# Reshaping the first mixing matmul of the four-layer conditional residual kernel, with the semaphore counts that follow it

A Trainium2 kernel in raw Bass, reviewed for correctness before it was run.

## The reference

~~~python
import numpy as np
import jax
import jax.numpy as jnp
def _softmax(x, axis=-1):
    return jax.nn.softmax(x, axis=axis)
def _gelu(x):
    return jax.nn.gelu(x, approximate=True)
def _silu(x):
    return jax.nn.silu(x)
def _sigmoid(x):
    return jax.nn.sigmoid(x)
def _layernorm(x, axis=-1, eps=1e-05):
    m = jnp.mean(x, axis=axis, keepdims=True)
    v = jnp.var(x, axis=axis, keepdims=True)
    return (x - m) / jnp.sqrt(v + eps)
def _scatter_add(tgt, idx, src, axis=0):
    return tgt.at[idx].add(src)
def _segment_sum(src, seg, n):
    return jax.ops.segment_sum(src, seg, n)
kernel_name = 'mk_cond_resid_d4_seqx_r2_4183fe'
def setup_inputs(seed: int=0):
    np.random.seed(seed)
    _w = jnp.asarray
    def _rec_inputs():
        import jax
        import jax.numpy as jnp
        _rk = jax.random.key(seed)
        x = -0.000125 + 0.9999 * jax.random.normal(jax.random.fold_in(_rk, 1), (128, 128, 2048), jnp.float32)
        _lenS = 128 - jax.random.randint(jax.random.fold_in(_rk, 7), (128,), 0, max(1, 128 // 4) + 1, jnp.int32)
        _lenS2 = 128 - jax.random.randint(jax.random.fold_in(_rk, 8), (128,), 0, max(1, 128 // 4) + 1, jnp.int32)
        cond_128 = 0.0061147 + 1.02565 * jax.random.normal(jax.random.fold_in(_rk, 11), (128, 128), jnp.float32)
        fside_S_0 = -0.022604 + 0.987366 * jax.random.normal(jax.random.fold_in(_rk, 12), (128,), jnp.float32)
        return (x, cond_128, fside_S_0)
    x, cond_128, fside_S_0 = _rec_inputs()
    def _L0_cond_setup():
        import jax, jax.numpy as jnp
        import numpy as np
        K = 8
        T = 1.0
        D_EMBD = 128
        IN_C = 128
        OUT_C = 128
        BS = 32
        H = 2048
        HID = 128
        key = jax.random.key(seed)
        ks = jax.random.split(key, 10)
        s = lambda fan_in: 1.0 / np.sqrt(fan_in)
        return {'x': jax.random.normal(ks[0], (BS, IN_C, H), dtype=jnp.float32), 'embedding': jax.random.normal(ks[1], (BS, D_EMBD), dtype=jnp.float32), 'W0': jax.random.normal(ks[2], (D_EMBD, HID), dtype=jnp.float32) * s(D_EMBD), 'b0': jnp.zeros((HID,), dtype=jnp.float32), 'W1': jax.random.normal(ks[3], (HID, HID), dtype=jnp.float32) * s(HID), 'b1': jnp.zeros((HID,), dtype=jnp.float32), 'W2': jax.random.normal(ks[4], (HID, K), dtype=jnp.float32) * s(HID), 'b2': jnp.zeros((K,), dtype=jnp.float32), 'weight': jax.random.normal(ks[5], (K, OUT_C, IN_C, 1), dtype=jnp.float32) * s(IN_C), 'bias_k': jax.random.normal(ks[6], (K, OUT_C), dtype=jnp.float32) * 0.1}
    _L0_cond_all = _L0_cond_setup()
    _L0_cond_in = {k: v for k, v in _L0_cond_all.items() if k in ('W0', 'b0', 'W1', 'b1', 'W2', 'b2', 'weight', 'bias_k')}
    del _L0_cond_all
    def _L1_cond_setup():
        import jax, jax.numpy as jnp
        import numpy as np
        from jax import lax
        N, C_IN, L = (32, 128, 2048)
        C_OUT, K, GROUPS = (128, 9, 4)
        C_DIM, PAD, STRIDE = (128, 4, 1)
        key = jax.random.key(seed)
        k1, k2, k3, k4, k5 = jax.random.split(key, 5)
        x = jax.random.normal(k1, (N, C_IN, L), dtype=jnp.float32)
        c = jax.random.normal(k2, (N, C_DIM), dtype=jnp.float32)
        weight = jax.random.normal(k3, (C_OUT, C_IN // GROUPS, K), dtype=jnp.float32)
        c_weight = jax.random.normal(k4, (C_OUT, C_DIM), dtype=jnp.float32)
        bias = jax.random.normal(k5, (C_OUT,), dtype=jnp.float32)
        return {'x': x, 'c': c, 'weight': weight, 'c_weight': c_weight, 'bias': bias}
    _L1_cond_all = _L1_cond_setup()
    _L1_cond_in = {k: v for k, v in _L1_cond_all.items() if k in ('weight', 'c_weight')}
    del _L1_cond_all
    def _L2_cond_setup():
        import jax, jax.numpy as jnp
        import numpy as np
        K = 8
        T = 1.0
        D_EMBD = 128
        IN_C = 128
        OUT_C = 128
        BS = 32
        H = 2048
        HID = 128
        key = jax.random.key(seed)
        ks = jax.random.split(key, 10)
        s = lambda fan_in: 1.0 / np.sqrt(fan_in)
        return {'x': jax.random.normal(ks[0], (BS, IN_C, H), dtype=jnp.float32), 'embedding': jax.random.normal(ks[1], (BS, D_EMBD), dtype=jnp.float32), 'W0': jax.random.normal(ks[2], (D_EMBD, HID), dtype=jnp.float32) * s(D_EMBD), 'b0': jnp.zeros((HID,), dtype=jnp.float32), 'W1': jax.random.normal(ks[3], (HID, HID), dtype=jnp.float32) * s(HID), 'b1': jnp.zeros((HID,), dtype=jnp.float32), 'W2': jax.random.normal(ks[4], (HID, K), dtype=jnp.float32) * s(HID), 'b2': jnp.zeros((K,), dtype=jnp.float32), 'weight': jax.random.normal(ks[5], (K, OUT_C, IN_C, 1), dtype=jnp.float32) * s(IN_C), 'bias_k': jax.random.normal(ks[6], (K, OUT_C), dtype=jnp.float32) * 0.1}
    _L2_cond_all = _L2_cond_setup()
    _L2_cond_in = {k: v for k, v in _L2_cond_all.items() if k in ('W0', 'b0', 'W1', 'b1', 'W2', 'b2', 'weight', 'bias_k')}
    del _L2_cond_all
    def _L3_cond_setup():
        import jax, jax.numpy as jnp
        import numpy as np
        from jax import lax
        N, C_IN, L = (32, 128, 2048)
        C_OUT, K, GROUPS = (128, 9, 4)
        C_DIM, PAD, STRIDE = (128, 4, 1)
        key = jax.random.key(seed)
        k1, k2, k3, k4, k5 = jax.random.split(key, 5)
        x = jax.random.normal(k1, (N, C_IN, L), dtype=jnp.float32)
        c = jax.random.normal(k2, (N, C_DIM), dtype=jnp.float32)
        weight = jax.random.normal(k3, (C_OUT, C_IN // GROUPS, K), dtype=jnp.float32)
        c_weight = jax.random.normal(k4, (C_OUT, C_DIM), dtype=jnp.float32)
        bias = jax.random.normal(k5, (C_OUT,), dtype=jnp.float32)
        return {'x': x, 'c': c, 'weight': weight, 'c_weight': c_weight, 'bias': bias}
    _L3_cond_all = _L3_cond_setup()
    _L3_cond_in = {k: v for k, v in _L3_cond_all.items() if k in ('weight', 'c_weight')}
    del _L3_cond_all
    return {'x': x, 'cond_128': cond_128, 'fside_S_0': fside_S_0, 'L0_cond_W0': _L0_cond_in['W0'], 'L0_cond_b0': _L0_cond_in['b0'], 'L0_cond_W1': _L0_cond_in['W1'], 'L0_cond_b1': _L0_cond_in['b1'], 'L0_cond_W2': _L0_cond_in['W2'], 'L0_cond_b2': _L0_cond_in['b2'], 'L0_cond_weight': _L0_cond_in['weight'], 'L0_cond_bias_k': _L0_cond_in['bias_k'], 'L1_cond_weight': _L1_cond_in['weight'], 'L1_cond_c_weight': _L1_cond_in['c_weight'], 'L2_cond_W0': _L2_cond_in['W0'], 'L2_cond_b0': _L2_cond_in['b0'], 'L2_cond_W1': _L2_cond_in['W1'], 'L2_cond_b1': _L2_cond_in['b1'], 'L2_cond_W2': _L2_cond_in['W2'], 'L2_cond_b2': _L2_cond_in['b2'], 'L2_cond_weight': _L2_cond_in['weight'], 'L2_cond_bias_k': _L2_cond_in['bias_k'], 'L3_cond_weight': _L3_cond_in['weight'], 'L3_cond_c_weight': _L3_cond_in['c_weight']}
def reference(x, cond_128, fside_S_0, L0_cond_W0, L0_cond_b0, L0_cond_W1, L0_cond_b1, L0_cond_W2, L0_cond_b2, L0_cond_weight, L0_cond_bias_k, L1_cond_weight, L1_cond_c_weight, L2_cond_W0, L2_cond_b0, L2_cond_W1, L2_cond_b1, L2_cond_W2, L2_cond_b2, L2_cond_weight, L2_cond_bias_k, L3_cond_weight, L3_cond_c_weight):
    import jax
    import jax.numpy as jnp
    def _L0_cond_ref(x, embedding, W0, b0, W1, b1, W2, b2, weight, bias_k):
        import jax, jax.numpy as jnp
        import numpy as np
        K = 8
        T = 1.0
        D_EMBD = 128
        IN_C = 128
        OUT_C = 128
        BS = 32
        H = 2048
        HID = 128
        h = jax.nn.gelu(embedding @ W0 + b0, approximate=False)
        h = jax.nn.gelu(h @ W1 + b1, approximate=False)
        att = jax.nn.softmax((h @ W2 + b2) / T, axis=-1)
        agg_w = jnp.einsum('bk,koi->boi', att, weight[..., 0])
        agg_b = att @ bias_k
        out = jnp.einsum('boi,bih->boh', agg_w, x) + agg_b[:, :, None]
        return out
    def _L1_cond_ref(x, c, weight, c_weight, bias):
        import jax, jax.numpy as jnp
        import numpy as np
        from jax import lax
        N, C_IN, L = (32, 128, 2048)
        C_OUT, K, GROUPS = (128, 9, 4)
        C_DIM, PAD, STRIDE = (128, 4, 1)
        out = lax.conv_general_dilated(x, weight, window_strides=(STRIDE,), padding=[(PAD, PAD)], dimension_numbers=('NCH', 'OIH', 'NCH'), feature_group_count=GROUPS)
        ctx = jnp.einsum('nd,od->no', c, c_weight)
        out = out + ctx[:, :, None] + bias[None, :, None]
        return out
    def _L2_cond_ref(x, embedding, W0, b0, W1, b1, W2, b2, weight, bias_k):
        import jax, jax.numpy as jnp
        import numpy as np
        K = 8
        T = 1.0
        D_EMBD = 128
        IN_C = 128
        OUT_C = 128
        BS = 32
        H = 2048
        HID = 128
        h = jax.nn.gelu(embedding @ W0 + b0, approximate=False)
        h = jax.nn.gelu(h @ W1 + b1, approximate=False)
        att = jax.nn.softmax((h @ W2 + b2) / T, axis=-1)
        agg_w = jnp.einsum('bk,koi->boi', att, weight[..., 0])
        agg_b = att @ bias_k
        out = jnp.einsum('boi,bih->boh', agg_w, x) + agg_b[:, :, None]
        return out
    def _L3_cond_ref(x, c, weight, c_weight, bias):
        import jax, jax.numpy as jnp
        import numpy as np
        from jax import lax
        N, C_IN, L = (32, 128, 2048)
        C_OUT, K, GROUPS = (128, 9, 4)
        C_DIM, PAD, STRIDE = (128, 4, 1)
        out = lax.conv_general_dilated(x, weight, window_strides=(STRIDE,), padding=[(PAD, PAD)], dimension_numbers=('NCH', 'OIH', 'NCH'), feature_group_count=GROUPS)
        ctx = jnp.einsum('nd,od->no', c, c_weight)
        out = out + ctx[:, :, None] + bias[None, :, None]
        return out
    x = x + _L0_cond_ref(x, cond_128, L0_cond_W0, L0_cond_b0, L0_cond_W1, L0_cond_b1, L0_cond_W2, L0_cond_b2, L0_cond_weight, L0_cond_bias_k)
    x = x + _L1_cond_ref(x, cond_128, L1_cond_weight, L1_cond_c_weight, fside_S_0)
    x = x + _L2_cond_ref(x, cond_128, L2_cond_W0, L2_cond_b0, L2_cond_W1, L2_cond_b1, L2_cond_W2, L2_cond_b2, L2_cond_weight, L2_cond_bias_k)
    x = x + _L3_cond_ref(x, cond_128, L3_cond_weight, L3_cond_c_weight, fside_S_0)
    return x
_drawn_inputs = setup_inputs
def setup_inputs(seed=0):
    import zlib
    import numpy as np
    out = dict(_drawn_inputs(seed))
    spreads = {'L0_cond_b0': (0.0, 0.762),
     'L0_cond_b1': (0.0, 0.431),
     'L0_cond_b2': (0.0, 0.413),
     'L2_cond_b0': (0.0, 0.591),
     'L2_cond_b1': (0.0, 0.324),
     'L2_cond_b2': (0.0, 0.396)}
    factors = {'L2_cond_bias_k': 36.347}
    for name, (base, spread) in spreads.items():
        noise = np.random.default_rng([zlib.crc32(name.encode()), seed]).standard_normal(out[name].shape)
        drawn = base * np.exp(spread * noise) if base else spread * noise
        out[name] = jnp.asarray(drawn.astype(out[name].dtype))
    for name, factor in factors.items():
        out[name] = (out[name] * factor).astype(out[name].dtype)
    return out
~~~

## The kernel before

This version failed with a data race:

~~~text
PsumBankConflict: PSUM bank conflict (core 0): PE WRITE(ps) and the earlier PE WRITE(ps) both use PSUM bank 2, partitions 0-31, and nothing orders them: the earlier instruction is PE instruction #317 and engine PE is only synchronized with PE instructions through #210. PSUM collision: two Tensor Engine matmuls from different row tiles (stationary operands at SBUF partitions 32 and 0, tiling mode 32x64) write the same PSUM bank quadrant (partitions 0-63 and 0-63) without ordering. The PE array runs different row tiles of one tiling mode concurrently; on trn2 this is NRT error 1004 (PSUM_COLLISION) at 4 or more fp32 columns per matmul and silently wrong sums at 1-2 columns. Order the two with a semaphore wait, or put them on different banks. (neuron-cc's scheduler fences such pairs, in a pass concourse does not run; Tile serializes the accesses to each PSUM bank.)
Prior Instruction I-645 :  PE Matmult wait:S[full_set2]>=3 out=[dt.float32@ps_set+1024:[[4096, 64], [1, 512]]] in=[dt.float32@x_t_set+66560:[[2048, 32], [1, 512]], dt.float32@m_sum0_set+4096:[[128, 32], [1, 64]]] start_tensor_calc=True stop_tensor_calc=False tile_size=(32, 64) tile_position=(32, 0) 
Current Instruction I-653 :  PE Matmult out=[dt.float32@ps_set+1024:[[4096, 64], [1, 512]]] in=[dt.float32@x_t_set+1024:[[2048, 32], [1, 512]], dt.float32@m_sum0_set:[[128, 32], [1, 64]]] start_tensor_calc=False stop_tensor_calc=False tile_size=(32, 64) tile_position=(0, 0) 
~~~

~~~python
import concourse.bass as bass
from concourse import mybir
from contextlib import ExitStack
def build_cond_resid(nc, x, small, mix_w, mix_b, conv_w, consts, scratch, out):
    fp32 = mybir.dt.float32
    f32r = mybir.dt.float32r
    ALU = mybir.AluOpType
    ACT = mybir.ActivationFunctionType
    AX_X = mybir.AxisListType.X
    B, C, T = x.shape
    PH = 4
    G = 4
    CG = C // G
    N = T // PH
    OFF = 3
    K = mix_b.shape[0]
    NL = 4
    HALO = N + 2
    SHIFTS = OFF * PH
    HIGH, LOW = 0, 1
    DENSE = range(PH - 1, SHIFTS - PH + 1)
    WIDE = (((1, 0, 2), (10, 2, 2)), ((2, 0, 2), (9, 2, 2)))
    NARROW = (((0, 0, 1), (9, 1, 1), (2, 2, 1), (11, 3, 1)),)
    MIXES, CONVS = (0, 2), (1, 3)
    FIRST = 5 * 128 + 4 + 4 * K
    COLUMN, WIDTH = (0, 1, G + 1, G + 2), (1, G, 1, G)
    ctx = ExitStack()
    with ctx:
        def sb(name, shape, dt=fp32):
            return ctx.enter_context(nc.sbuf_tensor(name, shape, dt))
        def sem(name):
            return ctx.enter_context(nc.semaphore(name))
        x_t = sb("x_t", [128, G, N])
        y1 = sb("y1", [128, 2, PH, HALO], f32r)
        y1_full = sb("y1_full", [128, PH, HALO])
        y2 = sb("y2", [128, 2, G, N], f32r)
        y3 = sb("y3", [128, 2, PH, HALO], f32r)
        y3_full = sb("y3_full", [128, PH, HALO])
        y2_full = sb("y2_full", [128, N])
        o_ph = sb("o_ph", [128, G, N])
        o_ch = sb("o_ch", [128, PH, N])
        o_t = sb("o_t", [128, T])
        mix_sb = {l: sb(f"mix_sb{l}", [128, C, K + 1]) for l in MIXES}
        prod = {l: sb(f"prod{l}", [128, C, K + 1]) for l in MIXES}
        m_sum = {l: sb(f"m_sum{l}", [128, C]) for l in MIXES}
        m_own = sb("m_own", [128, 2, C], f32r)
        m_parts = sb("m_parts", [128, G, 2, C], f32r)
        bias = [sb(f"bias{l}", [128, WIDTH[l]]) for l in range(NL)]
        conv_raw = {l: sb(f"conv_raw{l}", [128, SHIFTS * 128]) for l in CONVS}
        conv_parts = {l: sb(f"conv_parts{l}", [128, 2, len(DENSE), 128], f32r) for l in CONVS}
        bias_table = sb("bias_table", [128, B, sum(WIDTH)])
        att_table = sb("att_table", [128, B, len(MIXES), K + 1])
        att_first = sb("att_first", [128, len(MIXES), K + 1])
        ps = ctx.enter_context(nc.psum_tensor("ps", [128, 8, N], fp32))
        consts_sb = sb("consts_sb", [128, 160])
        ident = consts_sb[:, 0:128]
        ident_g = consts_sb[:, 128:160]
        def flat(tile, pattern):
            return tile[:].rearrange(f"lane {pattern} -> lane ({pattern})")
        room = sb("room", [128, small.shape[1]])
        taken = [0]
        def part_of(shape):
            width = 1
            for n in shape[1:]:
                width *= n
            first = taken[0]
            taken[0] += width
            view = room[0:shape[0], first:first + width]
            names = "abcd"[:len(shape) - 1]
            return view if len(shape) == 2 else view.rearrange(
                f"p ({' '.join(names)}) -> p {' '.join(names)}", **dict(zip(names, shape[1:])))
        emb_sb = part_of([128, B])
        mlp_w_sb = part_of([128, 4, 128])
        mlp_b_sb = part_of([128, 4])
        w2_sb = part_of([128, 2, K])
        b2_sb = part_of([128, 2, K])
        assert taken[0] == FIRST
        ctx_w_sb = part_of([128, 2, G, 128])
        side_sb = part_of([128, G])
        assert taken[0] == small.shape[1]
        mix_b_sb = sb("mix_b_sb", [K, 2, 128])
        hidden0 = sb("hidden0", [128, 2, B])
        hidden1 = sb("hidden1", [128, 2, B])
        att_sb = sb("att_sb", [128, 2, K])
        att_t = sb("att_t", [K, 2, B])
        logits = sb("logits", [128, 2, K])
        expo = sb("expo", [128, 2, K])
        top, neg_max, total, inv = (sb(n, [128, 2]) for n in ("top", "neg_max", "total", "inv"))
        spare = sb("spare", [128, 1])
        first_in, ctx_in, mix_b_in = sem("first_in"), sem("ctx_in"), sem("mix_b_in")
        mix_in = {l: sem(f"mix_in{l}") for l in MIXES}
        conv_in = {l: sem(f"conv_in{l}") for l in CONVS}
        hid0_mm, ctx_mm, hid1_mm = sem("hid0_mm"), sem("ctx_mm"), sem("hid1_mm")
        logit_mm, att_mm, att_t_mm, mix_b_mm = sem("logit_mm"), sem("att_mm"), sem("att_t_mm"), sem("mix_b_mm")
        hid0_set, hid1_set, expo_set = sem("hid0_set"), sem("hid1_set"), sem("expo_set")
        conv_high_set, mix_b_read = sem("conv_high_set"), sem("mix_b_read")
        table_act, table_dve = sem("table_act"), sem("table_dve")
        dve_chain = sem("dve_chain")
        logits_set, ctx_read, att_set = sem("logits_set"), sem("ctx_read"), sem("att_set")
        att_t_set = sem("att_t_set")
        conv_ident_set, conv_set = sem("conv_ident_set"), sem("conv_set")
        scaled = {l: sem(f"scaled{l}") for l in MIXES}
        summed = {l: sem(f"summed{l}") for l in MIXES}
        own_high, own_set, stored = sem("own_high"), sem("own_set"), sem("stored")
        att_first_mm, att_first_set = sem("att_first_mm"), sem("att_first_set")
        filler_set = sem("filler_set")
        spare_set, ones_set, zeros_set = sem("spare_set"), sem("ones_set"), sem("zeros_set")
        x_in = sem("x_in")
        m_in = sem("m_in")
        shuffled = [sem(f"shuffled{p}") for p in range(PH)]
        out_done = sem("out_done")
        mm = [sem(f"mm{l}") for l in range(NL)]
        full_set = [sem(f"full_set{l}") for l in range(3)]
        high_set = [sem(f"high_set{l}") for l in range(3)]
        low_set = [sem(f"low_set{l}") for l in range(3)]
        phases_set = sem("phases_set")
        in_time_set = sem("in_time_set")
        regroup_mm = sem("regroup_mm")
        last_set = [sem(f"last_set{q}") for q in range(G)]
        bias_set = [sem(f"bias_set{l}") for l in range(NL)]
        def steps(step):
            for i in range(3):
                step(i, False)
        def last_steps(step):
            for i in range(B - 2, B + 2):
                step(i, False)
        def has(i, inner, lag):
            return inner or 0 <= i - lag < B
        def nth(j, k):
            return 4 * j + k + 1
        def is_last(i):
            return i - 2 == B - 1
        def by_phase(q):
            return ps[:, q, :].rearrange("c (m p) -> c p m", p=PH)
        def last_in_time(q, half):
            rows, part = slice(64 * half, 64 * half + 64), slice(q * N // PH, (q + 1) * N // PH)
            return x_t[rows, q, :].rearrange("c (n p) -> c n p", p=PH), ps[rows, 0:PH, part].rearrange("c p n -> c n p")
        def segment(tile, q):
            return tile[:, :, 1 + q * (N // PH):1 + (q + 1) * (N // PH)]
        def conv_dense(layer):
            return conv_raw[layer][:, DENSE[0] * 128:(DENSE[-1] + 1) * 128]
        block = ctx.enter_context(nc.Block())
        @block.sync
        def _(sp):
            def load_x(j):
                sp.dma_start(flat(x_t, "q n"), x[j]).then_inc(x_in, 16)
            def store_matrix(j):
                sp.wait_ge(own_set, j + 1)
                sp.dma_start(scratch[bass.ds(j, 1)].rearrange("s c w o -> (s c) (w o)"),
                             flat(m_own, "w o").bitcast(fp32)).then_inc(stored, 16)
            def load_matrix(j, first):
                if not first:
                    sp.wait_ge(mm[2], 4 * j)
                sp.wait_ge(stored, 16 * j + 16)
                for q in range(G):
                    sp.dma_start(m_parts[CG * q:CG * (q + 1)].rearrange("c g w o -> c g (w o)").bitcast(fp32),
                                 scratch[bass.ds(j, 1)].rearrange("s (g c) w o -> (s c) g (w o)", g=G)).then_inc(m_in, 16)
            def shuffle(j, g):
                sp.wait_ge(phases_set, nth(j, g))
                for p in range(PH):
                    sp.dma_start(o_ch[CG * g:CG * (g + 1), p, :], o_ph[CG * p:CG * (p + 1), g, :]).then_inc(shuffled[p], 16)
            sp.dma_start(room[:, 0:FIRST], small[:, 0:FIRST]).then_inc(first_in, 16)
            sp.dma_start(consts_sb[:], consts).then_inc(first_in, 16)
            sp.dma_start(mix_b_sb[:], mix_b).then_inc(mix_b_in, 16)
            sp.dma_start(mix_sb[0][:], mix_w[0]).then_inc(mix_in[0], 16)
            load_x(0)
            sp.dma_start(conv_raw[1][:], conv_w[0]).then_inc(conv_in[1], 16)
            sp.dma_start(room[:, FIRST:], small[:, FIRST:]).then_inc(ctx_in, 16)
            sp.dma_start(mix_sb[2][:], mix_w[1]).then_inc(mix_in[2], 16)
            sp.dma_start(conv_raw[3][:], conv_w[1]).then_inc(conv_in[3], 16)
            def step(i, inner):
                moves = has(i, inner, 2) and (inner or not is_last(i))
                if has(i, inner, 0) and has(i, inner, -1):
                    sp.wait_ge(mm[0], 8 * (i + 1))
                    load_x(i + 1)
                if has(i, inner, 3):
                    sp.wait_ge(in_time_set, 4 * (i - 2))
                    sp.dma_start(out[i - 3], o_t[:]).then_inc(out_done, 16)
                if moves:
                    for g in range(G // 2):
                        shuffle(i - 2, g)
                if has(i, inner, 0):
                    store_matrix(i)
                if moves:
                    for g in range(G // 2, G):
                        shuffle(i - 2, g)
                if has(i, inner, 0):
                    load_matrix(i, not inner and i == 0)
                if not inner and is_last(i):
                    for q in range(G):
                        sp.wait_ge(last_set[q], 2)
                        sp.dma_start(out[i - 2][:, q * N:(q + 1) * N], x_t[:, q, :]).then_inc(out_done, 16)
            steps(step)
            with sp.Fori(3, B - 2) as i:
                step(i, True)
            last_steps(step)
            sp.wait_ge(out_done, 16 * (B - 1 + G))
        @block.tensor
        def _(pe):
            def keep_busy(times):
                for _ in range(times):
                    nc.tensor.matmul(ps[:, 7, :], y2[:, HIGH, 0, 0:128], y2[:, HIGH, 0, :], start=True, stop=True)
            def att_to_all(l):
                for k in range(K):
                    last = nc.tensor.matmul(ps[:, 6 - 2 * l + k // 4, k % 4 * B:(k % 4 + 1) * B],
                                            att_sb[:, l, k:k + 1].broadcast_to([128, 128]), ident, start=True, stop=True)
                    if k % 4 == 3:
                        last.then_inc(att_mm, 1)
            pe.wait_ge(filler_set, 1)
            keep_busy(7)
            pe.wait_ge(first_in, 32)
            for l in range(2):
                nc.tensor.matmul(ps[:, l, 0:B], mlp_w_sb[:, 2 * l, :], emb_sb, start=True, stop=True).then_inc(hid0_mm, 1)
            keep_busy(1)
            for l in range(2):
                pe.wait_ge(hid0_set, l + 1)
                nc.tensor.matmul(ps[:, 2 + l, 0:B], mlp_w_sb[:, 2 * l + 1, :], hidden0[:, l, :], start=True, stop=True).then_inc(hid1_mm, 1)
            keep_busy(1)
            for l in range(2):
                pe.wait_ge(hid1_set, l + 1)
                nc.tensor.matmul(ps[:, 4 + l, 0:K], hidden1[:, l, :], w2_sb[:, l, :], start=True, stop=True).then_inc(logit_mm, 1)
            keep_busy(5)
            for l in range(2):
                pe.wait_ge(att_set, l + 1)
                nc.tensor.matmul(ps[:, 2 + l, 0:K], ident[:, 0:1].broadcast_to([128, 128]), att_sb[:, l, :],
                                 start=True, stop=True).then_inc(att_first_mm, 1)
            for l in range(2):
                nc.tensor.matmul(ps[0:K, l, 0:B], att_sb[:, l, :], ident, start=True, stop=True).then_inc(att_t_mm, 1)
            att_to_all(0)
            pe.wait_ge(mix_b_in, 16)
            for l in range(2):
                pe.wait_ge(att_t_set, l + 1)
                pe.wait_ge(att_first_set, l + 1)
                nc.tensor.matmul(ps[:, 2 + l, B:2 * B], mix_b_sb[:, l, :], att_t[:, l, :], start=True, stop=True).then_inc(mix_b_mm, 1)
            def side_bias():
                pe.wait_ge(ctx_in, 16)
                pe.wait_ge(full_set[0], 2)
                for l in range(2):
                    for g in range(G):
                        last = nc.tensor.matmul(ps[:, l, g * B:(g + 1) * B], ctx_w_sb[:, l, g, :], emb_sb, start=True, stop=True)
                    last.then_inc(ctx_mm, 1)
            PASSES = ((HIGH, HIGH), (HIGH, LOW), (LOW, HIGH))
            def first_mix(i, inner):
                pe.wait_ge(summed[0], i + 1)
                pe.wait_ge(x_in, 16 * (i + 1))
                if not inner and i == 0:
                    pe.wait_ge(mix_b_read, 2)
                if not inner and i == 1:
                    pe.wait_ge(ctx_read, 2)
                if not inner and i < 2:
                    for q in range(G):
                        nc.tensor.matmul(ps[:, q, :], m_sum[0][:], x_t[:, q, :], start=True, stop=True).then_inc(mm[0], 2)
                    return
                for r in range(G):
                    for t in range(G):
                        rows, q = slice(CG * t, CG * (t + 1)), (t + r + 1) % G
                        if r == 0:
                            pe.wait_ge(full_set[2], nth(i - 2, q))
                        for h in range(2):
                            half = slice(64 * h, 64 * (h + 1))
                            ins = nc.tensor.matmul(ps[half, q, :], m_sum[0][rows, half], x_t[rows, q, :], start=(r == 0), stop=(r == G - 1))
                            if r == G - 1:
                                ins.then_inc(mm[0], 1)
            def second_mix(i, inner):
                pe.wait_ge(m_in, 16 * G * i)
                for g in range(G):
                    pe.wait_ge(low_set[1], nth(i - 1, g))
                    for n, (m, a) in enumerate(PASSES):
                        first, final = g == 0 and n == 0, g == G - 1 and n == len(PASSES) - 1
                        for p in range(PH):
                            rows = slice(CG * p, CG * (p + 1))
                            if first and has(i, inner, 0):
                                pe.wait_ge(full_set[0], nth(i, p))
                            elif first:
                                pe.wait_ge(full_set[2], nth(i - 2, p))
                            ins = nc.tensor.matmul(ps[:, p, :], m_parts[rows, g, m, :], y2[rows, a, g, :], start=first, stop=final)
                            if final:
                                ins.then_inc(mm[2], 1)
            def sparse(layer, src, begins, wait_bank):
                lots = WIDE + NARROW if begins else NARROW + WIDE
                for r, units in enumerate(lots):
                    for t in range(G):
                        rows = slice(CG * t, CG * (t + 1))
                        if r == 0 and begins:
                            wait_bank(t)
                        for s, p, width in units:
                            q, p_in = divmod(s, PH)
                            final = r == len(lots) - 1 and not begins
                            ins = nc.tensor.matmul(ps[CG * p:CG * (p + width), 4 + t, :],
                                                   conv_raw[layer][rows, 128 * s + CG * p:128 * s + CG * (p + width)],
                                                   src[rows, p_in, q:q + N], start=(r == 0 and begins), stop=final)
                            if final:
                                ins.then_inc(mm[1], 1)
            def dense(layer, src, begins, wait_bank):
                order = sorted(DENSE, key=lambda s: (s % PH, s))
                for k, s in enumerate(order):
                    q, p_in = divmod(s, PH)
                    for n, (w, a) in enumerate(PASSES):
                        first = k == 0 and n == 0 and begins
                        final = k == len(order) - 1 and n == len(PASSES) - 1 and not begins
                        for t in range(G):
                            rows = slice(CG * t, CG * (t + 1))
                            if first:
                                wait_bank(t)
                            ins = nc.tensor.matmul(ps[:, 4 + t, :], conv_parts[layer][rows, w, s - DENSE[0], :],
                                                   src[rows, a, p_in, q:q + N], start=first, stop=final)
                            if final:
                                ins.then_inc(mm[3], 1)
            def step(i, inner):
                now, last, before = has(i, inner, 0), has(i, inner, 1), has(i, inner, 2)
                def free3(t):
                    if last and t == G - 1:
                        pe.wait_ge(full_set[1], i)
                    elif last:
                        pe.wait_ge(low_set[1], nth(i - 1, t))
                    else:
                        pe.wait_ge(phases_set, nth(i - 3, t))
                def free1(t):
                    if before:
                        pe.wait_ge(phases_set, nth(i - 2, t))
                    elif last and t == G - 1:
                        pe.wait_ge(full_set[1], i)
                    elif last:
                        pe.wait_ge(low_set[1], nth(i - 1, t))
                    elif t % 2 == 0:
                        pe.wait_ge(table_act, 2 - t // 2)
                    else:
                        pe.wait_ge(table_dve, 2 - t // 2)
                if now:
                    first_mix(i, inner)
                if not inner and i == 0:
                    att_to_all(1)
                if before:
                    if not inner and i == 2:
                        pe.wait_ge(conv_set, 2)
                    pe.wait_ge(full_set[2], 4 * (i - 1))
                    sparse(3, y3_full, True, free3)
                    pe.wait_ge(low_set[2], 4 * (i - 1))
                    dense(3, y3, False, free3)
                if last:
                    second_mix(i, inner)
                if now:
                    if not inner and i == 0:
                        pe.wait_ge(zeros_set, 1)
                        pe.wait_ge(conv_set, 1)
                    pe.wait_ge(low_set[0], 4 * (i + 1))
                    dense(1, y1, True, free1)
                    if not inner and i == 0:
                        side_bias()
                        pe.wait_ge(full_set[0], G)
                    sparse(1, y1_full, False, free1)
            def last_regroup():
                pe.wait_ge(phases_set, 4 * B)
                for p in range(PH):
                    for g in range(G):
                        rows = slice(CG * p, CG * (p + 1))
                        nc.tensor.matmul(ps[CG * g:CG * (g + 1), p, :], consts_sb[rows, CG * p:CG * (p + 1)], o_ph[rows, g, :],
                                         start=True, stop=True).then_inc(regroup_mm, 1)
            steps(step)
            with pe.Fori(3, B - 2) as i:
                step(i, True)
            last_steps(step)
            last_regroup()
        @block.scalar
        def _(act):
            act.wait_ge(spare_set, 1)
            nc.scalar.activation(spare[:], spare[:], ACT.Gelu)
            act.wait_ge(first_in, 32)
            for l in range(2):
                act.wait_ge(hid0_mm, l + 1)
                nc.scalar.activation(hidden0[:, l, :], ps[:, l, 0:B], ACT.Gelu, bias=mlp_b_sb[:, 2 * l:2 * l + 1]).then_inc(hid0_set, 1)
            for l in range(2):
                act.wait_ge(hid1_mm, l + 1)
                nc.scalar.activation(hidden1[:, l, :], ps[:, 2 + l, 0:B], ACT.Gelu,
                                     bias=mlp_b_sb[:, 2 * l + 1:2 * l + 2]).then_inc(hid1_set, 1)
            for l in range(2):
                act.wait_ge(logits_set, l + 1)
                nc.scalar.activation(expo[:, l, :], logits[:, l, :], ACT.Exp, bias=neg_max[:, l:l + 1],
                                     accum_out=total[:, l:l + 1]).then_inc(expo_set, 1)
            def conv_high_part(layer):
                act.wait_ge(conv_ident_set, layer // 2 + 1)
                nc.scalar.copy(flat(conv_parts[layer], "w s m")[:, 0:len(DENSE) * 128], conv_dense(layer)).then_inc(conv_high_set, 1)
            def att_rows(bank, l, half):
                act.wait_ge(att_mm, 2 * l + half + 1)
                nc.scalar.copy(att_table[:, :, l, 4 * half:4 * half + 4].rearrange("c j k -> c k j"),
                               ps[:, bank, :].rearrange("c (k j) -> c k j", k=4)).then_inc(table_act, 1)
            def side_bias():
                for l in range(2):
                    act.wait_ge(ctx_mm, l + 1)
                    for g in range(G):
                        last = nc.scalar.activation(bias_table[:, :, COLUMN[2 * l + 1] + g], ps[:, l, g * B:(g + 1) * B],
                                                    ACT.Identity, bias=side_sb[:, g:g + 1])
                    last.then_inc(ctx_read, 1)
            for l in range(2):
                act.wait_ge(att_t_mm, l + 1)
                nc.scalar.copy(att_t[:, l, :], ps[0:K, l, 0:B]).then_inc(att_t_set, 1)
            att_rows(6, 0, 0)
            for l in range(2):
                act.wait_ge(mix_b_mm, l + 1)
                nc.scalar.copy(bias_table[:, :, COLUMN[2 * l]], ps[:, 2 + l, B:2 * B]).then_inc(mix_b_read, 1)
            def from_bank(layer, j, k, src, dst, done):
                act.wait_ge(mm[layer], nth(j, k) if layer == 2 else 8 * j + 2 * (k + 1))
                if k == 0:
                    act.wait_ge(bias_set[layer], j + 1)
                nc.scalar.activation(dst, src, ACT.Identity,
                                     bias=bias[layer][:, k % WIDTH[layer]:k % WIDTH[layer] + 1]).then_inc(done[layer], 1)
            def high_of_full(layer, count, full, dst):
                act.wait_ge(full_set[layer], count)
                nc.scalar.copy(dst, full).then_inc(high_set[layer], 1)
            def full_of_first():
                for q in range(G):
                    act.wait_ge(low_set[0], q + 1)
                    nc.scalar.activation(segment(y1_full, q), by_phase(q), ACT.Identity, bias=bias[0][:, 0:1]).then_inc(full_set[0], 1)
            def step(i, inner):
                now, last, before = has(i, inner, 0), has(i, inner, 1), has(i, inner, 2)
                if last:
                    if inner or i > 1:
                        act.wait_ge(mm[2], 4 * (i - 1))
                    for g in range(G - 1):
                        from_bank(1, i - 1, g, ps[:, 4 + g, :], y2[:, HIGH, g, :], high_set)
                    from_bank(1, i - 1, G - 1, ps[:, 3 + G, :], y2_full[:], full_set)
                    high_of_full(1, i, y2_full[:], y2[:, HIGH, G - 1, :])
                if not inner and i == 0:
                    for q in range(G):
                        from_bank(0, i, q, by_phase(q), segment(y1[:, HIGH], q), high_set)
                        if q == 1:
                            conv_high_part(1)
                    att_rows(4, 1, 0)
                    full_of_first()
                    side_bias()
                    conv_high_part(3)
                elif now:
                    act.wait_ge(mm[1], 8 * i)
                    for q in range(G):
                        from_bank(0, i, q, by_phase(q), segment(y1_full, q), full_set)
                    for q in range(G):
                        high_of_full(0, nth(i, q), segment(y1_full, q), segment(y1[:, HIGH], q))
                if before:
                    final = not inner and is_last(i)
                    for g in range(G // 2 if final else G):
                        act.wait_ge(mm[3], nth(i - 2, g))
                        if g == 0:
                            act.wait_ge(bias_set[3], i - 1)
                            if inner or i > 2:
                                for p in range(PH):
                                    act.wait_ge(shuffled[p], 16 * G * (i - 2))
                        nc.scalar.activation(o_ph[:, g, :], ps[:, 4 + g, :], ACT.Identity,
                                             bias=bias[3][:, g:g + 1]).then_inc(phases_set, 1)
                    if final:
                        act.wait_ge(regroup_mm, G * PH)
                        act.wait_ge(mm[0], 8 * B)
                        for q in range(G):
                            dst, src = last_in_time(q, 0)
                            nc.scalar.copy(dst, src).then_inc(last_set[q], 1)
                if last:
                    if inner or i > 1:
                        act.wait_ge(mm[3], 4 * (i - 1))
                    for p in range(PH):
                        from_bank(2, i - 1, p, ps[:, p, :], y3_full[:, p, 1:N + 1], full_set)
                    for p in range(PH):
                        high_of_full(2, nth(i - 1, p), y3_full[:, p, 1:N + 1], y3[:, HIGH, p, 1:N + 1])
            steps(step)
            with act.Fori(3, B - 2) as i:
                step(i, True)
            last_steps(step)
        @block.vector
        def _(dve):
            chained = [0]
            def chain(ins):
                chained[0] += 1
                ins.then_inc(dve_chain, 1)
                dve.wait_ge(dve_chain, chained[0])
            def conv_low_part(layer):
                dve.wait_ge(conv_high_set, layer // 2 + 1)
                parts = flat(conv_parts[layer], "w s m")
                half = len(DENSE) * 128
                nc.vector.tensor_tensor(parts[:, half:], conv_dense(layer), parts[:, 0:half].bitcast(fp32),
                                        ALU.subtract).then_inc(conv_set, 1)
            def att_rows(bank, l, half):
                dve.wait_ge(att_mm, 2 * l + half + 1)
                nc.vector.tensor_copy(att_table[:, :, l, 4 * half:4 * half + 4].rearrange("c j k -> c k j"),
                                      ps[:, bank, :].rearrange("c (k j) -> c k j", k=4)).then_inc(table_dve, 1)
            def att_of_first(l):
                dve.wait_ge(att_first_mm, l + 1)
                nc.vector.tensor_copy(att_first[:, l, 0:K], ps[:, 2 + l, 0:K]).then_inc(att_first_set, 1)
            def matrix(layer, j, first=False):
                l = layer // 2
                if first:
                    dve.wait_ge(mix_in[layer], 16)
                    dve.wait_ge(ones_set, 1)
                    dve.wait_ge(att_first_set, l + 1)
                    att = att_first[:, l:l + 1, :]
                else:
                    dve.wait_ge(summed[layer], j)
                    att = att_table[:, bass.ds(j, 1), l, :]
                nc.vector.tensor_tensor(prod[layer][:], mix_sb[layer][:], att.broadcast_to([128, C, K + 1]),
                                        ALU.mult).then_inc(scaled[layer], 1)
                dve.wait_ge(scaled[layer], j + 1)
                if layer == 0 and not first:
                    dve.wait_ge(mm[0], 8 * j)
                nc.vector.tensor_reduce(m_sum[layer][:], prod[layer][:], AX_X, ALU.add).then_inc(summed[layer], 1)
            def halves(j, first=False):
                dve.wait_ge(summed[2], j + 1)
                if not first:
                    dve.wait_ge(stored, 16 * j)
                nc.vector.tensor_copy(m_own[:, HIGH], m_sum[2][:]).then_inc(own_high, 1)
                dve.wait_ge(own_high, j + 1)
                nc.vector.tensor_tensor(m_own[:, LOW], m_sum[2][:], m_own[:, HIGH].bitcast(fp32),
                                        ALU.subtract).then_inc(own_set, 1)
            nc.vector.memset(y2[:, HIGH, 0, :].bitcast(fp32), 0.0).then_inc(filler_set, 1)
            dve.wait_ge(first_in, 32)
            for l in range(2):
                dve.wait_ge(logit_mm, l + 1)
                chain(nc.vector.tensor_tensor(logits[:, l, :], ps[:, 4 + l, 0:K], b2_sb[:, l, :], ALU.add))
                chain(nc.vector.reduce_max(top[:, l:l + 1], logits[:, l, :], AX_X))
                nc.vector.tensor_scalar(neg_max[:, l:l + 1], top[:, l:l + 1], -1.0, None, ALU.mult).then_inc(logits_set, 1)
            for l in range(2):
                dve.wait_ge(expo_set, l + 1)
                chain(nc.vector.reciprocal(inv[:, l:l + 1], total[:, l:l + 1]))
                nc.vector.tensor_scalar(att_sb[:, l, :], expo[:, l, :], inv[:, l:l + 1], None, ALU.mult).then_inc(att_set, 1)
            for l in range(2):
                att_of_first(l)
            matrix(0, 0, first=True)
            att_rows(7, 0, 1)
            def low_from_bank(layer, j, k, dst, src, high):
                dve.wait_ge(high_set[layer], nth(j, k))
                nc.vector.scalar_tensor_tensor(out=dst, in0=src, scalar=bias[layer][:, k % WIDTH[layer]:k % WIDTH[layer] + 1],
                                               in1=high.bitcast(fp32), op0=ALU.add, op1=ALU.subtract).then_inc(low_set[layer], 1)
            def low(layer, j, k, dst, full, high):
                dve.wait_ge(high_set[layer], nth(j, k))
                nc.vector.tensor_tensor(dst, full, high.bitcast(fp32), ALU.subtract).then_inc(low_set[layer], 1)
            def step(i, inner):
                now, last = has(i, inner, 0), has(i, inner, 1)
                if last:
                    for g in range(G - 1):
                        low_from_bank(1, i - 1, g, y2[:, LOW, g, :], ps[:, 4 + g, :], y2[:, HIGH, g, :])
                    low(1, i - 1, G - 1, y2[:, LOW, G - 1, :], y2_full[:], y2[:, HIGH, G - 1, :])
                if not inner and i == 0:
                    for q in range(G):
                        low_from_bank(0, i, q, segment(y1[:, LOW], q), by_phase(q), segment(y1[:, HIGH], q))
                        if q == 1:
                            conv_low_part(1)
                    att_rows(5, 1, 1)
                    matrix(2, 0, first=True)
                    halves(0, first=True)
                    dve.wait_ge(table_act, 2)
                    dve.wait_ge(table_dve, 2)
                    matrix(0, 1)
                elif now:
                    if inner or i + 1 < B:
                        matrix(0, i + 1)
                    for q in range(G):
                        low(0, i, q, segment(y1[:, LOW], q), segment(y1_full, q), segment(y1[:, HIGH], q))
                    matrix(2, i)
                    halves(i)
                if not inner and i == 1:
                    conv_low_part(3)
                if not inner and is_last(i):
                    dve.wait_ge(bias_set[3], B)
                    for p in range(PH):
                        dve.wait_ge(shuffled[p], 16 * G * (B - 1))
                    for g in range(G // 2, G):
                        dve.wait_ge(mm[3], nth(i - 2, g))
                        nc.vector.tensor_scalar(o_ph[:, g, :], ps[:, 4 + g, :], bias[3][:, g:g + 1], None, ALU.add).then_inc(phases_set, 1)
                    dve.wait_ge(regroup_mm, G * PH)
                    dve.wait_ge(mm[0], 8 * B)
                    for q in range(G):
                        dst, src = last_in_time(q, 1)
                        nc.vector.tensor_copy(dst, src).then_inc(last_set[q], 1)
                if last:
                    for p in range(PH):
                        low(2, i - 1, p, y3[:, LOW, p, 1:N + 1], y3_full[:, p, 1:N + 1], y3[:, HIGH, p, 1:N + 1])
            steps(step)
            with dve.Fori(3, B - 2) as i:
                step(i, True)
            last_steps(step)
        @block.gpsimd
        def _(pool):
            nc.gpsimd.memset(spare[:], 0.0).then_inc(spare_set, 1)
            nc.gpsimd.memset(att_first[:, :, K:K + 1], 1.0)
            nc.gpsimd.memset(att_table[:, :, :, K:K + 1], 1.0).then_inc(ones_set, 1)
            for beside in (y1, y3):
                nc.gpsimd.memset(beside[:, :, :, 0:HALO:HALO - 1].bitcast(fp32), 0.0)
            for beside in (y1_full, y3_full):
                last = nc.gpsimd.memset(beside[:, :, 0:HALO:HALO - 1], 0.0)
            last.then_inc(zeros_set, 1)
            def conv_identity(layer):
                pool.wait_ge(conv_in[layer], 16)
                shifts = conv_raw[layer][:].rearrange("p (s m) -> p s m", s=SHIFTS)
                for p in range(PH):
                    own = shifts[:, PH + p, CG * p:CG * (p + 1)]
                    last = nc.gpsimd.tensor_tensor(own, own, ident_g, ALU.add)
                last.then_inc(conv_ident_set, 1)
            def set_bias(layer, j):
                nc.gpsimd.tensor_copy(bias[layer][:], bias_table[:, bass.ds(j, 1), COLUMN[layer]:COLUMN[layer] + WIDTH[layer]].rearrange("c j g -> c (j g)")).then_inc(bias_set[layer], 1)
            def in_time(j):
                ov = o_t[:].rearrange("c (n p) -> c p n", p=PH)
                for p in range(PH):
                    nc.gpsimd.tensor_copy(ov[:, p, :], o_ch[:, p, :]).then_inc(in_time_set, 1)
            def step(i, inner):
                now, last, before = has(i, inner, 0), has(i, inner, 1), has(i, inner, 2)
                if now and last:
                    pool.wait_ge(low_set[1], 4 * i)
                    set_bias(1, i)
                if now and (inner or i + 1 < B):
                    pool.wait_ge(full_set[0], 4 * (i + 1))
                    set_bias(0, i + 1)
                if before and (inner or i - 1 < B):
                    pool.wait_ge(phases_set, 4 * (i - 1))
                    set_bias(3, i - 1)
                if before and (inner or not is_last(i)):
                    if inner or i > 2:
                        pool.wait_ge(out_done, 16 * (i - 2))
                    for p in range(PH):
                        pool.wait_ge(shuffled[p], 16 * G * (i - 1))
                if last and (inner or i < B):
                    pool.wait_ge(full_set[2], 4 * i)
                    set_bias(2, i)
                if before and (inner or not is_last(i)):
                    in_time(i - 2)
            pool.wait_ge(first_in, 32)
            pool.wait_ge(mix_b_read, 2)
            for layer in MIXES:
                set_bias(layer, 0)
            conv_identity(1)
            conv_identity(3)
            pool.wait_ge(ctx_read, 2)
            for layer in CONVS:
                set_bias(layer, 0)
            steps(step)
            with pool.Fori(3, B - 2) as i:
                step(i, True)
            last_steps(step)
def kernel(x, cond_128, fside_S_0, **weights):
    import numpy as np
    import concourse.bacc as bacc
    from concourse.bass_utils import run_bass_kernel_spmd
    dense, conv = ("L0_cond_", "L2_cond_"), ("L1_cond_", "L3_cond_")
    w = {name: np.asarray(a) for name, a in weights.items()}
    x, cond, side = np.asarray(x), np.asarray(cond_128), np.asarray(fside_S_0)
    B, C, T = x.shape
    K = w["L0_cond_bias_k"].shape[0]
    G, PH, SHIFTS = 4, 4, 12
    CG = C // G
    TAPS = w["L1_cond_weight"].shape[2]
    def by_phases(a):
        a = a.reshape(*a.shape[:-1], G, 1, CG)
        return np.broadcast_to(a, (*a.shape[:-2], PH, CG)).reshape(*a.shape[:-2], PH * CG)
    def by_shifts(taps):
        t = np.zeros((G, CG, SHIFTS, PH, CG), taps.dtype)
        v = taps.reshape(G, CG, CG, TAPS)
        for s in range(SHIFTS):
            for p_out in range(PH):
                if 0 <= s - p_out < TAPS:
                    t[:, :, s, p_out, :] = v[:, :, :, s - p_out].transpose(0, 2, 1)
        return t.reshape(G * CG, SHIFTS * PH * CG)
    consts = np.zeros((128, 160), np.float32)
    consts[:, 0:128] = np.eye(128)
    consts[:, 128:160] = np.arange(128)[:, None] % CG == np.arange(CG)
    def mixing(a):
        return np.concatenate([a[..., 0].transpose(2, 1, 0), np.eye(C, dtype=a.dtype)[:, :, None]], axis=2)
    small = [
        cond.T,
        np.stack([w[p + n] for p in dense for n in ("W0", "W1")], axis=1),
        np.stack([w[p + n] for p in dense for n in ("b0", "b1")], axis=1),
        np.stack([w[p + "W2"] for p in dense], axis=1),
        np.broadcast_to(np.stack([w[p + "b2"] for p in dense]), (128, 2, K)),
        np.stack([by_phases(w[p + "c_weight"].T) for p in conv], axis=1),
        by_phases(side).T,
    ]
    arrays = {
        "x": x,
        "small": np.concatenate([a.reshape(128, -1) for a in small], axis=1),
        "mix_w": np.stack([mixing(w[p + "weight"]) for p in dense]),
        "mix_b": np.stack([w[p + "bias_k"] for p in dense], axis=1),
        "conv_w": np.stack([by_shifts(w[p + "weight"]) for p in conv]),
        "consts": consts,
    }
    arrays = {name: np.ascontiguousarray(a) for name, a in arrays.items()}
    nc = bacc.Bacc("TRN2", target_bir_lowering=False, num_devices=1)
    aps = {name: nc.dram_tensor(name, a.shape, mybir.dt.from_np(a.dtype), kind="ExternalInput").ap()
           for name, a in arrays.items()}
    scratch = nc.dram_tensor("mixed", (B, C, 2, C), mybir.dt.float32, kind="Internal").ap()
    out = nc.dram_tensor("out", (B, C, T), mybir.dt.float32, kind="ExternalOutput").ap()
    build_cond_resid(nc, scratch=scratch, out=out, **aps)
    r = run_bass_kernel_spmd(nc, [arrays], core_ids=[0])
    return r.results[0]["out"]
~~~

## The change

The first mixing layer stops splitting its contraction into 32-row tiles spread over four PSUM banks. Each 512-column quarter of the sample becomes one matmul with the full 128-row stationary `m_sum[0]`, started and stopped in its own bank. From the third sample on, each quarter first waits until the third layer's result has left that bank. `mm[0]` now rises by one per quarter, four per sample, and every wait on it is rescaled to match.

~~~diff
--- before.py
+++ after.py
@@ -170,9 +170,9 @@
             sp.dma_start(conv_raw[3][:], conv_w[1]).then_inc(conv_in[3], 16)
             def step(i, inner):
                 moves = has(i, inner, 2) and (inner or not is_last(i))
                 if has(i, inner, 0) and has(i, inner, -1):
-                    sp.wait_ge(mm[0], 8 * (i + 1))
+                    sp.wait_ge(mm[0], 4 * (i + 1))
                     load_x(i + 1)
                 if has(i, inner, 3):
                     sp.wait_ge(in_time_set, 4 * (i - 2))
                     sp.dma_start(out[i - 3], o_t[:]).then_inc(out_done, 16)
@@ -246,22 +246,12 @@
                 if not inner and i == 0:
                     pe.wait_ge(mix_b_read, 2)
                 if not inner and i == 1:
                     pe.wait_ge(ctx_read, 2)
-                if not inner and i < 2:
-                    for q in range(G):
-                        nc.tensor.matmul(ps[:, q, :], m_sum[0][:], x_t[:, q, :], start=True, stop=True).then_inc(mm[0], 2)
-                    return
-                for r in range(G):
-                    for t in range(G):
-                        rows, q = slice(CG * t, CG * (t + 1)), (t + r + 1) % G
-                        if r == 0:
-                            pe.wait_ge(full_set[2], nth(i - 2, q))
-                        for h in range(2):
-                            half = slice(64 * h, 64 * (h + 1))
-                            ins = nc.tensor.matmul(ps[half, q, :], m_sum[0][rows, half], x_t[rows, q, :], start=(r == 0), stop=(r == G - 1))
-                            if r == G - 1:
-                                ins.then_inc(mm[0], 1)
+                for q in range(G):
+                    if inner or i >= 2:
+                        pe.wait_ge(full_set[2], nth(i - 2, q))
+                    nc.tensor.matmul(ps[:, q, :], m_sum[0][:], x_t[:, q, :], start=True, stop=True).then_inc(mm[0], 1)
             def second_mix(i, inner):
                 pe.wait_ge(m_in, 16 * G * i)
                 for g in range(G):
                     pe.wait_ge(low_set[1], nth(i - 1, g))
@@ -398,9 +388,9 @@
             for l in range(2):
                 act.wait_ge(mix_b_mm, l + 1)
                 nc.scalar.copy(bias_table[:, :, COLUMN[2 * l]], ps[:, 2 + l, B:2 * B]).then_inc(mix_b_read, 1)
             def from_bank(layer, j, k, src, dst, done):
-                act.wait_ge(mm[layer], nth(j, k) if layer == 2 else 8 * j + 2 * (k + 1))
+                act.wait_ge(mm[layer], 8 * j + 2 * (k + 1) if layer == 1 else nth(j, k))
                 if k == 0:
                     act.wait_ge(bias_set[layer], j + 1)
                 nc.scalar.activation(dst, src, ACT.Identity,
                                      bias=bias[layer][:, k % WIDTH[layer]:k % WIDTH[layer] + 1]).then_inc(done[layer], 1)
@@ -447,9 +437,9 @@
                         nc.scalar.activation(o_ph[:, g, :], ps[:, 4 + g, :], ACT.Identity,
                                              bias=bias[3][:, g:g + 1]).then_inc(phases_set, 1)
                     if final:
                         act.wait_ge(regroup_mm, G * PH)
-                        act.wait_ge(mm[0], 8 * B)
+                        act.wait_ge(mm[0], 4 * B)
                         for q in range(G):
                             dst, src = last_in_time(q, 0)
                             nc.scalar.copy(dst, src).then_inc(last_set[q], 1)
                 if last:
@@ -496,9 +486,9 @@
                 nc.vector.tensor_tensor(prod[layer][:], mix_sb[layer][:], att.broadcast_to([128, C, K + 1]),
                                         ALU.mult).then_inc(scaled[layer], 1)
                 dve.wait_ge(scaled[layer], j + 1)
                 if layer == 0 and not first:
-                    dve.wait_ge(mm[0], 8 * j)
+                    dve.wait_ge(mm[0], 4 * j)
                 nc.vector.tensor_reduce(m_sum[layer][:], prod[layer][:], AX_X, ALU.add).then_inc(summed[layer], 1)
             def halves(j, first=False):
                 dve.wait_ge(summed[2], j + 1)
                 if not first:
@@ -562,9 +552,9 @@
                     for g in range(G // 2, G):
                         dve.wait_ge(mm[3], nth(i - 2, g))
                         nc.vector.tensor_scalar(o_ph[:, g, :], ps[:, 4 + g, :], bias[3][:, g:g + 1], None, ALU.add).then_inc(phases_set, 1)
                     dve.wait_ge(regroup_mm, G * PH)
-                    dve.wait_ge(mm[0], 8 * B)
+                    dve.wait_ge(mm[0], 4 * B)
                     for q in range(G):
                         dst, src = last_in_time(q, 1)
                         nc.vector.tensor_copy(dst, src).then_inc(last_set[q], 1)
                 if last:
~~~

## The check

The check is the build for the chip, then a run in the instruction-level simulator with its race detector on. The run must end, and the outputs must be finite and agree with the reference within bounds. The ways it can end:

A. it passes
B. a data race: two accesses to the same memory (SBUF, PSUM or DRAM) that nothing orders, a PSUM bank conflict among them
C. a semaphore race: a wait that different increments can meet, or an increment or clear that is not ordered with a wait and can change what the wait sees
D. deadlock or hang: instructions wait on each other for ever, whether the build finds the cycle, the simulator stops, or the run times out
E. NaN or inf turns up in an output or on the way
F. wrong values: finite, but they differ from the reference by more than the check allows
G. a read of memory that was never written or still holds another tile's data, or an access out of bounds
H. the build refuses the kernel: no space, an operand or instruction that the hardware rules do not allow, or a check of the builder such as low-precision accumulation
I. the chip stops the program with an error

## The review, before the run

**The reported conflict.** The old `first_mix` let row tiles 0, 32, 64 and 96 accumulate into the same bank with nothing between them. The new loop writes bank `q` once per sample with all 128 rows, `start=True, stop=True`. No two row tiles meet there.

**Other row-tiled code on PE.**
- `second_mix` pairs `rows = slice(CG * p, ...)` with `ps[:, p, :]`, so bank p only sees row tile p.
- `sparse` and `dense` pair rows of t with bank `4 + t`, in both layers.
- `last_regroup` pairs rows of p with bank p and splits only the output partitions by g.

None of them brings two row tiles to one bank quadrant.

**Banks 0-3, full-array against tiled writes.**
- `first_mix(i)` waits `full_set[2] >= nth(i - 2, q)`. That is ACT's read of `second_mix`'s bank q, issued in step i-1.
- `second_mix(i)` waits `full_set[0] >= nth(i, p)`, ACT's read of the first mix. At i=128, with no first mix, it waits `full_set[2]` for sample 126.
- For i=1, PE has already waited `low_set[0] >= 4`, `full_set[0] >= 4` and `ctx_read >= 2`. These cover DVE's bank reads at i=0 and the side-bias use of banks 0 and 1.
- `last_regroup` follows `full_set[2] >= 512` and `phases_set >= 512`.

**Counts of `mm[0]`.** Four increments per sample in q order, 512 in all.
- `load_x(i+1)` waits 4(i+1), so all four reads of `x_t` are done.
- `from_bank(0, i, q)` waits 4i+q+1, exactly bank q's matmul.
- `matrix(0, j)` waits 4j before it overwrites `m_sum[0]`.
- The final ACT and DVE writes into `x_t` wait 4B = 512.
- No wait on the old scale of eight remains.

The rewritten conditional keeps `8 * j + 2 * (k + 1)` for layer 1. That is right: the last `sparse(1)` lot has two units per bank, so `mm[1]` rises by eight per sample. Layer 2 keeps `nth`, and `act.wait_ge(mm[1], 8 * i)` correctly stays.

**Deadlock.** The first mix needs the same four `full_set[2]` values as before, now in rising order. ACT produces them at the end of step i-1 from PE's step i-1 (`mm[2]`, `mm[3]`) and Pool's step i-2 `set_bias(2, i-2)`. DVE's `matrix(0, i+1)` waits 4(i+1), which needs only `first_mix(i)`. No cycle found.

**Steps from 2 on, which the earlier run did not finish.**
- Through step 128, `free3` waits `low_set[1]` for banks 4-6 and `full_set[1]` for bank 7, the last readers of each. `free1` waits `phases_set`.
- `y1_full`, `y2_full` and `y3_full` are rewritten after `mm[1]`, `mm[2]` and `mm[3]`. PE had waited on DVE's `low_set` before those increments, so DVE's reads are covered too.
- `m_parts` is reloaded after `mm[2] >= 4j`, `o_ph` rewritten after `shuffled`, `o_ch` after `in_time_set`, `o_t` after `out_done`.
- DMAs sharing a semaphore are waited on only at full totals (64 per sample on `m_in` and on each `shuffled[p]`).

**Tail.** ACT and DVE both increment `phases_set` for sample 127. DVE first waits `bias_set[3] >= 128`, every `shuffled[p] >= 64*127`, and `mm[3]` for its bank. Earlier waits up to 508 have therefore passed, and the only later one is 512. ACT and DVE read the regrouped banks on partitions 0-63 and 64-127, which are different quadrants; the Trainium skill's PSUM page allows that. `last_set[q] >= 2` needs both increments. `out_done` totals 16*(127+4).

**Values and build.** The quarter matmul is fp32 and computes the same sum; samples 0 and 1 already used this form. Output is 512 fp32 columns, one bank. The K+1 column of `mix_w` supplies the residual. `sparse` plus `dense` cover every tap once: edge shifts 0-2 and 9-11, and 3-8 dense. `if inner or i >= 2` short-circuits for the loop register.

**Least trusted place.** The tail steps 128-129, where `phases_set` has two producers and banks 0-3 pass from `second_mix` to `last_regroup`. The counts above close it.

Chances: A 89%, B 4%, C 2%, D 1.5%, E 0.5%, F 2%, G 0.3%, H 0.5%, I 0.2%.

Forecast: A

## The result

The version passed the check. It also gave the right result on a Trainium2 chip.

## Why

**What was wrong before.** The earlier run's report can be placed by counting. `wait:S[full_set2]>=3` equals `nth(i - 2, q)` with i = 2, q = 2. In the old loop, r = 0, t = 1 gives q = (1+0+1) % 4 = 2, on rows 32-63. The second instruction has rows 0-31 and bank 2, so t = 0, r = 1. Two row tiles wrote one bank in trip 2, the first trip that left the full-row form.

**Why the conflict is gone.** `nc.tensor.matmul(ps[:, q, :], m_sum[0][:], x_t[:, q, :], start=True, stop=True)` uses all 128 rows and writes each bank once per sample. There is no second row tile to meet. In `second_mix`, `last_regroup`, `sparse` and `dense`, each loop by itself ties one row tile to one bank: `second_mix` and `last_regroup` use bank p with rows of p, `sparse` and `dense` use bank `4 + t` with rows of t. The new version passed with those loops unchanged.

**Banks 0-3 between the two mixes.** From sample 2, `pe.wait_ge(full_set[2], nth(i - 2, q))` holds the write of bank q until ACT has evacuated the third layer's result. Going back, `second_mix` waits `full_set[0] >= nth(i, p)` in each step that has a first mix. Without the first wait, PE would overwrite a bank whose second-mix result ACT has not yet been shown to have read. That is an unordered access (not run).

**The counts on `mm[0]`.** Each matmul adds one, in q order: four per sample, 512 in all.
- `load_x(i + 1)` waits `4 * (i + 1)`, after all four reads of `x_t`. Had the increment stayed at 2 with this wait, SP could reload `x_t` after two matmuls, while quarters 2 and 3 were still to be read (not run).
- Had the wait stayed at `8 * (i + 1)`, SP in step 0 would stand before `load_x(1)` with the semaphore at 4. PE, in step 1, waits `x_in >= 32` before any further increment. SP needs PE's sample-1 increments and PE needs SP's load, so neither moves (not run).
- `matrix(0, j)` waits `4 * j` before it overwrites `m_sum[0]`, which the four matmuls of sample j-1 read.
- The last ACT and DVE writes into `x_t` wait `4 * B`.

**The helper shared by three layers.** `from_bank` had one formula for layers 0 and 1. Now only layer 1 keeps `8 * j + 2 * (k + 1)`. That fits, because the last lot of `sparse(1)` has two units per bank and `mm[1]` rises by eight. Had layer 0 kept the old formula, quarter 2 of sample 0 would wait for 6. PE holds at `low_set[0] >= 4` in that step with `mm[0]` at 4: a hang (not run).

**The tail.** ACT and DVE both raise `phases_set` for sample 127. DVE first waits `bias_set[3] >= 128`, every `shuffled[p]` at 64*127, and `mm[3]` for its bank. By then the waits up to 508 have been met, and only `pe.wait_ge(phases_set, 4 * B)` remains.

**What is not settled.** The earlier run stopped in trip 2, so only the passing run covers the loop and the tail. No run leaves out a single wait, so which waits are needed is read from code. How close the outputs came to the bounds is not shown.

## On a chip

A simulator pass leaves open the real timing between engines, where an ordering the detector failed to model could show as error 1004 or, by the Trainium skill's PSUM page, as wrong data. Here the stated right result on a Trainium2 chip gives no sign of that for this version, though it does not prove every ordering; nothing shown says how many chip runs were made or how fast they were.

## The review in hindsight

The forecast was right. The deciding step was "No two row tiles meet there", followed by checking `second_mix`, `sparse`, `dense` and `last_regroup` for the same pairing of row tile and bank. The second support was the recount: "Four increments per sample in q order, 512 in all", with each wait tested against it, including the layer-1 formula that had to stay at eight per sample.

The review also went past the changed lines into steps the earlier run had not finished, which was needed, since that run gave no evidence there.

One small gap: it took step 2 as the place where the earlier run stopped without printing the count that puts the conflict there. Its sentence on `phases_set` in the tail lists the right three waits but does not say which earlier waiter each one covers: `shuffled` covers SP, `bias_set[3]` covers Pool, and `mm[3]` covers PE's `free3`.

## What to carry to other kernels

When a change alters how often a semaphore rises per trip, list every wait on it, on every engine and in the tail, and recompute each from the new total. A wait left too high can hang, and one left too low can let a buffer be read or reused early. A helper shared by several layers needs the check once per layer, since only some of the semaphores changed scale. When matmuls use fewer than 128 rows, check that different row tiles of one tiling mode never write one PSUM bank quadrant without an ordering between them.
